# A change to a kernel

A Trainium2 kernel in raw Bass. Each change is traced through the code before it is run; then its result is given, and at the end why.

## The inputs

From the reference program:

~~~python
kernel_name = 'mk_metaformer_d4_conv_nchw256_r4_406051'
~~~

The reference program's inputs, by name, type and shape:

~~~text
x: float32 [8, 64, 16, 16]
L0_conv_Wq: float32 [64, 64]
L0_conv_bq: float32 [64]
L0_conv_Wk: float32 [64, 64]
L0_conv_bk: float32 [64]
L0_conv_Wv: float32 [128, 64]
L0_conv_bv: float32 [128]
L0_conv_Wf: float32 [64, 64]
L0_conv_bf: float32 [64]
L0_conv_bn_gamma: float32 [64]
L0_conv_bn_beta: float32 [64]
L0_conv_bn_mean: float32 [64]
L0_conv_bn_var: float32 [64]
L0_ffn_router_w: float32 [8, 64]
L0_ffn_w1: float32 [8, 64, 64]
L0_ffn_b1: float32 [8, 64]
L0_ffn_w2: float32 [8, 64, 64]
L0_ffn_b2: float32 [8, 64]
L1_conv_qkv_w: float32 [192, 64]
L1_conv_qkv_b: float32 [192]
L1_conv_fc_w: float32 [4, 4]
L1_conv_fc_b: float32 [4]
L1_conv_ln_g: float32 [16]
L1_conv_ln_b: float32 [16]
L1_conv_proj_w: float32 [64, 64]
L1_conv_proj_b: float32 [64]
L1_ffn_gate_w: float32 [64, 16]
L1_ffn_gate_b: float32 [16]
L1_ffn_w1: float32 [16, 64, 128]
L1_ffn_w2: float32 [16, 64, 128]
L1_ffn_w3: float32 [16, 128, 64]
L2_conv_phi_w: float32 [24, 256]
L2_conv_phi_b: float32 [24]
L2_conv_rms_w: float32 [256]
L2_conv_alpha_pre: float32 [1]
L2_conv_alpha_post: float32 [1]
L2_conv_alpha_res: float32 [1]
L2_conv_conv_w: float32 [64, 64, 3, 3]
L2_conv_conv_b: float32 [64]
L2_ffn_router_w: float32 [8, 64]
L2_ffn_w1: float32 [8, 64, 64]
L2_ffn_b1: float32 [8, 64]
L2_ffn_w2: float32 [8, 64, 64]
L2_ffn_b2: float32 [8, 64]
L3_conv_codebook: float32 [256, 64]
L3_ffn_gate_w: float32 [64, 8]
L3_ffn_gate_b: float32 [8]
L3_ffn_W1: float32 [8, 64, 128]
L3_ffn_b1: float32 [8, 128]
L3_ffn_W2: float32 [8, 128, 64]
L3_ffn_b2: float32 [8, 64]
~~~

## The kernel

This version passes the check below. Parts that the changes do not touch are left out, as marked.

~~~python
import concourse.bass as bass
from concourse import mybir
from contextlib import ExitStack
B, C, H, W = 8, 64, 16, 16
P = 128
NT = B * H * W // P
HALF = NT // 2
NPIX = H * W
DILS = (1, 2, 4, 8)
PADX = 8
CODES = 256
EPS_C, EPS_T = 1e-6, 1e-5
# ... lines 13 to 16 left out
PACKS = {
    "x": [("xT", P, NT * C)],
    "c0": [("wqkv", P, 256), ("bqkv", P, 256), ("ident", P, P), ("headmask", P, 128),
           ("headmean", P, P), ("blockmask", P, 16), ("wf", P, 64), ("bf", P, 64), ("bng", P, 64), ("bnb", P, 64),
           ("bnm", P, 64), ("bnv", P, 64)],
    "c1": [("xR", P, NT * C)],
    "r": [("rw0", P, 8), ("rw1", P, 16), ("rw2", P, 8), ("rw3", P, 8), ("gb1", P, 16), ("gb3", P, 8),
          ("b1_0", P, 4), ("b1_2", P, 4), ("b1_3", P, 8), ("b2_0", 16, 64), ("b2_2", 16, 64), ("b2_3", 16, 64),
          ("rank8", P, 8), ("rank16", P, 16)],
# ... lines 26 to 32 stand in the diff
    "m2": [("w1_2", P, 512)],
    "m3": [("w1_3", P, 1024), ("w2_3", P, 512)],
}
STAGED = ("m0", "m1", "m2", "m3")
WSCALE = 64.0
CSCALE = 16.0
SPREAD = [0, 2]
DIRECT = [1, 3]
SPLIT = [("r", "rw0"), ("m0", "w1_0"), ("r", "rw1"), ("m1", "w1_1"),
         ("m1", "wu_1"), ("m1", "w2_1"), ("l2", "convw"), ("r", "rw2"), ("m2", "w1_2"), ("l2", "cbT"),
         ("r", "rw3"), ("m3", "w1_3"), ("m3", "w2_3")]
SPLIT_COLS = 512
PACK_OF = {name: pk for pk, name in SPLIT}
HIGHS = ["w1_1", "wu_1", "w2_1", "w1_3", "rw0", "w1_0", "rw1", "rw2", "w1_2", "rw3", "w2_3",
         "convw", "cbT"]
POOL_LOWS = ["convw", "cbT"]
# ... lines 49 to 54 left out
def pack_columns(spec):
    at, where = 0, {}
    for name, rows, cols in spec:
        where[name] = (at, rows, cols)
        at += cols
    return where, at
def metaformer(nc: bass.Bass, dram, codebook, out):
    fp32, fp16, i32, u32 = mybir.dt.float32, mybir.dt.float16, mybir.dt.int32, mybir.dt.uint32
# ... lines 63 to 66 left out
    with ctx:
        def sb(name, shape, dt=fp32):
            return ctx.enter_context(nc.sbuf_tensor(name, shape, dt))
        def sem(name):
            return ctx.enter_context(nc.semaphore(name))
        packs, K = {}, {}
        kvx_mem = sb("kvx_mem", [P, 3 * (NT + 2 * PADX) * 2 * C])
        staged_at = NT * 256
        for pk, spec in PACKS.items():
            where, width = pack_columns(spec)
            if pk in STAGED:
                packs[pk] = kvx_mem[:, staged_at:staged_at + width]
                staged_at += width
            else:
                packs[pk] = sb("pack_" + pk, [P, width])[:, :]
            for name, (at, rows, cols) in where.items():
                K[name] = packs[pk][0:rows, at:at + cols]
        where, width = pack_columns(HALF_PACK)
        packs["half"] = sb("pack_half", [P, width], fp16)[:, :]
        for name, (at, rows, cols) in where.items():
            K[name] = packs["half"][0:rows, at:at + cols]
        at, _, cols = where["sel0"]
        K["sel0_rows"] = packs["half"][0:P, at:at + cols]
        WH, WL = {}, {}
# ... lines 91 to 94 left out
        both = sb("both", [P, 2, NT, C])
        res = both[:, 0, :, :]
        base = sb("base", [P, NT, C])
        xn = sb("xn", [P, NT, C])
# ... lines 99 to 107 left out
        qkv = kvx_mem[:, 0:NT * 256].rearrange("p (t c) -> p t c", c=256)
        big = sb("big", [P, 2 * 2304])
# ... lines 110 to 119 left out
        eg = big[:, 2048:3072].rearrange("p (j n) -> p j n", j=4)
        qkg = big[:, 3072:4096].rearrange("p (j n) -> p j n", j=4)
# ... lines 122 to 125 left out
        q1 = sb("q1", [P, NT, C])
# ... lines 127 to 141 left out
        fq = qC[:, :, :].rearrange("p i (t c) -> p (i t) c", c=C)
        stack = kvx_mem[:, 0:3 * NT * P // 2].bitcast(fp16).rearrange("p (r x t) -> p r x t", r=3, t=P)
# ... lines 144 to 153 left out
        sc = sb("sc", [P, 8])
        cbs = sb("cbs", [P, 64])
        cb2 = big[:, 1024:1024 + CODES]
        code_norm = sb("code_norm", [1, 2, CODES], fp16)
        minus = sb("minus", [1, P], fp16)
        nd = kvx_mem[:, 0:NT * CODES].rearrange("p (a c) -> p a c", a=NT)
# ... lines 160 to 166 stand in the diff
        o1 = sb("o1", [P, NT, 16])
        o2 = sb("o2", [P, NT, 16])
        rm = [sb(f"rm{i}", [P, NT]) for i in range(6)]
        c2 = sb("c2", [P, NT, 32], fp16)
        cT = sb("cT", [P, NT * P], fp16)
        b2s = sb("b2s", [P, 2, 64], fp16)
        DEPTH = 8
        HIGH_LAG, LAG, PLAIN_LAG = 2, 5, 3
        ring = DEPTH * 512
        g = kvx_mem[:, 0:ring].rearrange("p (a c) -> p a c", a=DEPTH)
        gw = kvx_mem[:, ring:2 * ring].rearrange("p (a c) -> p a c", a=DEPTH)
        gh = kvx_mem[:, 2 * ring:5 * ring // 2].bitcast(fp16).rearrange("p (a c) -> p a c", a=DEPTH)
        gl = kvx_mem[:, 5 * ring // 2:3 * ring].bitcast(fp16).rearrange("p (a c) -> p a c", a=DEPTH)
        acc_out = big[:, 0:512].rearrange("p (a n) -> p a n", a=2)
# ... lines 181 to 187 stand in the diff
            "norm_begun kvn_out heads_ready gate_out gmax_ready gexp_ready gated wf_in wf_out "
            "logits_out sub_ready exp_ready comb_ready comb_T comb_act comb_vec b2_ready "
            "h_out act_out cb_out weighted out_added pair_weighed pair_folded routed b2_both acc_copied acc_T skip_added unit_high unit_low_vec unit_low_pool second_out acc_in "
# ... lines 191 to 197 stand in the diff
        TRN = [x for x in SPL if x != "ln4"]
        units = [m["E"] * m["D2"] // P for m in MOE]
        first_unit = [chunks * sum(units[:m]) for m in range(4)]
        def spreads(m):
            return chunks * sum(units[a] for a in SPREAD if a < m)
        def added_before(m):
# ... lines 204 to 209 left out
        AFTER_MOE = ("ln2", "ln4", "ln6")
# ... lines 211 to 213 left out
        slots = [big[:, 768 * n:768 * n + 768] for n in range(6)] + \
                [pool_prod[:, 768 * n:768 * n + 768] for n in range(3)]
        logit_slots = slots[0:8] + [slots[8]] * 4
        PITCH = (NT + PADX) * C
        queries = kvx_mem[:, 0:NT * C].rearrange("p (x c) -> p x c", c=C)
        def rows3(r, a, x):
            at = PITCH * (1 + 2 * (1, 0, 2).index(r) + a) + C * x
            return kvx_mem[:, at:at + NT * C].rearrange("p (x c) -> p x c", c=C)
        def planes(first, count, tiles, c0, c1):
            plane = first[:, 0:tiles, c0:c1]
            (part, parts), tile, one = plane.ap
            return bass.AP(plane.tensor, plane.offset, [[part, parts], [PITCH, count], tile, one])
        def taps(r, i, a, c0, c1):
            first = rows3(r, a, -DILS[i])[:, :, c0:c1]
            (part, parts), (tile, tiles), (one, cols) = first.ap
            return bass.AP(first.tensor, first.offset,
                           [[part, parts], [DILS[i] * tile, 3], [tile, tiles], [one, cols]])
        @block.sync
# ... lines 232 to 237 stand in the diff
                sp.dma_start(out[:, t, :], res[:, t, :]).then_inc(S["stored"], 16)
            sp.wait_ge(S["stored"], 16 * chunks)
        @block.gpsimd
        def _(pool):
            def scale_weights(names):
                for name in names:
                    pool.wait_ge(loaded[PACK_OF[name]], 16)
# ... lines 245 to 247 left out
            def weight_lows(names):
                for name in names:
# ... lines 250 to 252 left out
                    for at in range(0, cols, SPLIT_COLS):
                        part = slice(at, min(at + SPLIT_COLS, cols))
                        last = nc.gpsimd.tensor_tensor(WL[name][:, part], K[name][:, part], WH[name][:, part],
                                                       ALU.subtract)
# ... lines 257 to 269 left out
            pool.wait_ge(loaded["c0"], 16)
            nc.gpsimd.tensor_tensor(center[:, :], center[:, :], K["ident"], ALU.add).then_inc(S["center_set"], 1)
            nc.gpsimd.tensor_scalar(negid, K["ident"], -1 / WSCALE, 1.0, ALU.mult, ALU.mult)\
# ... lines 273 to 275 left out
            def unit_lows(m):
                for k in range(chunks * units[m]):
                    if low_on_pool(m, k):
                        n = first_unit[m] + k
                        pool.wait_ge(S["unit_high"], added_before(m) + k + 1)
                        nc.gpsimd.tensor_tensor(gl[:, n % DEPTH, :], gw[:, n % DEPTH, :], gh[:, n % DEPTH, :],
                                                ALU.subtract).then_inc(S["unit_low_pool"], 1)
            def plain_lows():
                pool.wait_ge(S["routed"], 1)
                for k in range(chunks * units[3]):
                    if low_on_pool(3, k):
                        n = first_unit[3] + k
                        pool.wait_ge(S["unit_high"], added_before(3) + k + 1)
                        nc.gpsimd.tensor_tensor(gl[:, n % DEPTH, :], g[:, n % DEPTH, :], gh[:, n % DEPTH, :],
                                                ALU.subtract).then_inc(S["unit_low_pool"], 1)
            pool.wait_ge(S["b2_ready"], 1)
            scale_weights(["convw", "cbT"])
            weight_lows(["convw", "cbT"])
# ... lines 294 to 299 left out
            nc.gpsimd.tensor_tensor(cb2, K["cbT"], K["cbT"], ALU.mult).then_inc(S["cb_sq"], 1)
            pool.wait_ge(S["post_ready"], 1)
            nc.gpsimd.tensor_tensor(base[:, :, :], res[:, :, :],
                                    cbs[:, :].unsqueeze(1).broadcast_to([P, NT, C]), ALU.add)\
                .then_inc(S["bias_added"], 1)
            pool.wait_ge(S["bias_added"], 1)
# ... lines 306 to 316 stand in the diff
            for pk in ("c0", "half", "c1", "m0", "l1", "m2", "w2"):
                act.dma_start(packs[pk], dram[pk]).then_inc(loaded[pk], 16)
            def high(name, c, src=xn):
                act.wait_ge(S["src_ready"], chunks * SPL.index(name) + c + 1)
                nc.scalar.activation(xt[:, 4 * c:4 * c + 4, 0, :], src[:, 4 * c:4 * c + 4, :], ACT.Copy)\
                    .then_inc(S["high_ready"], 1)
            def split(name, between=None):
                src = {"stk": stk, "fln": fx}.get(name, xn)
                for c in range(2 if name in AFTER_MOE else 0, chunks):
                    high(name, c, src)
                if between:
                    between()
                if name in TRN:
                    act.wait_ge(S["halves_T"], 2 * TRN.index(name) + 1)
                    nc.scalar.activation(xs[:, 0:1024], bank[6][:, :].bitcast(fp16), ACT.Copy)\
                        .then_inc(S["chan_act"], 1)
            def copy_out(m, c):
# ... lines 334 to 337 left out
                nc.scalar.activation(acc_out[:, c % 2, :], bank[6 + c % 2][:, 0:256], ACT.Copy)\
                    .then_inc(S["acc_copied"], 1)
            def channels_in(half, where):
                act.wait_ge(S["res_T"], half + 1)
                nc.scalar.activation(x_channels[:, 512 * half:512 * half + 512], bank[where][:, :], ACT.Copy)\
# ... lines 343 to 346 left out
            def moe(m):
                cfg = MOE[m]
                E = cfg["E"]
# ... lines 350 to 354 left out
                if m in SPREAD:
                    act.wait_ge(S["comb_T"], 2 * SPREAD.index(m) + 1)
                    nc.scalar.activation(cT[0:2 * E, 0:1024], bank[4][0:2 * E, :].bitcast(fp16), ACT.Copy)\
# ... lines 358 to 406 left out
            def weight_high(name):
                act.wait_ge(loaded[PACK_OF[name]], 16)
                nc.scalar.activation(WH[name], K[name], ACT.Copy, scale=WSCALE).then_inc(S["weight_high"], 1)
# ... lines 410 to 421 left out
            nc.scalar.activation(x_channels[:, 0:512], bank[6][:, :], ACT.Copy).then_inc(S["x_chan"], 1)
            act.wait_ge(S["centred"], 1)
            nc.scalar.activation(wc[:, :], bank[5][:, 0:256], ACT.Copy).then_inc(S["wc_in"], 1)
            act.wait_ge(S["x_T"], 2)
            nc.scalar.activation(x_channels[:, 512:1024], bank[7][:, :], ACT.Copy).then_inc(S["x_chan"], 1)
# ... lines 427 to 450 left out
            nc.scalar.activation(K["qkvw"], bank[0][:, 0:192], ACT.Copy).then_inc(S["wq_in"], 1)
            low_pieces_in(8, 12)
            split("ln1")
            act.wait_ge(loaded["r"], 16)
# ... lines 455 to 458 left out
            for n, (i, r) in enumerate(SHIFTS):
                act.wait_ge(S["shift_out"], n + 1)
                nc.scalar.activation(planes(rows3(r, 0, 0), 2, NT, 16 * i, 16 * i + 16),
                                     bank[4 + n % 4][:, :].rearrange("p (a x c) -> p a x c", a=2, c=16),
                                     ACT.Copy).then_inc(S["shift_in"], 1)
# ... lines 464 to 467 left out
            split("stk")
# ... lines 469 to 472 left out
            split("fln")
            split("ln3")
            moe(1)
            load_table(ACT.Exp)
            split("ln4")
            for x in range(NT):
                if x == 8:
                    act.wait_ge(S["cz_ready"], 1)
                    nc.scalar.activation(hx[:, 8:24], co[:, 8:24], ACT.Exp).then_inc(S["ce_ready"], 1)
                    nc.scalar.activation(hx[:, 0:8], co[:, 0:8], ACT.Exp, scale=-1.0).then_inc(S["ce_ready"], 1)
                act.wait_ge(S["stack_T"], x + 1)
                nc.scalar.activation(stack[:, :, x, :], bank[2 + x % 4][:, 0:3 * P].rearrange("p (r t) -> p r t", r=3),
                                     ACT.Copy).then_inc(S["stack_act"], 1)
            act.wait_ge(S["post_ready"], 1)
            for h in range(2):
                act.wait_ge(S["conv_out"], h + 1)
                nc.scalar.activation(fx[:, 8 * h:8 * h + 8, :], bank[h][:, :].rearrange("p (x c) -> p x c", c=C),
                                     ACT.Copy, scale=sc[:, 5:6]).then_inc(S["conv_scaled"], 1)
            split("ln5")
            moe(2)
            def squares(h):
                nc.scalar.activation(fq[:, 8 * h:8 * h + 8, :], xn[:, 8 * h:8 * h + 8, :], ACT.Square)\
                    .then_inc(S["z_squared"], 1)
            squares(0)
            load_table(ACT.Exp)
            split("ln6", between=lambda: squares(1))
            for x in range(NT):
                act.wait_ge(S["zz_ready"], x // 8 + 1)
                act.wait_ge(S["dot_out"], x // 2 + 1)
# ... lines 502 to 507 stand in the diff
        def _(dve):
            V = nc.vector
            steps = [0]
            def seq(ins):
                steps[0] += 1
                ins.then_inc(S["vec_step"], 1)
                dve.wait_ge(S["vec_step"], steps[0])
            def bc(ap, n):
                return ap.unsqueeze(len(ap.shape)).broadcast_to(list(ap.shape) + [n])
            def row(ap, n):
                return ap.unsqueeze(1).broadcast_to([ap.shape[0], n] + list(ap.shape[1:]))
# ... lines 519 to 532 left out
            def low(name, c, src=xn):
                t = slice(4 * c, 4 * c + 4)
                dve.wait_ge(S["high_ready"], chunks * SPL.index(name) + c + 1)
                V.tensor_tensor(xt[:, t, 1, :], src[:, t, :], xt[:, t, 0, :], ALU.subtract)\
                    .then_inc(S["low_ready"], 1)
            def split(name):
                src = {"stk": stk, "fln": fx}.get(name, xn)
                for c in range(2 if name in AFTER_MOE else 0, chunks):
                    low(name, c, src)
                if name in TRN:
                    dve.wait_ge(S["halves_T"], 2 * TRN.index(name) + 2)
                    V.tensor_copy(xs[:, 1024:2048], bank[7][:, :].bitcast(fp16)).then_inc(S["chan_vec"], 1)
# ... lines 545 to 553 left out
            def moments(x0, x1, eps):
                st, t = bst[:, x0:x1, :], slice(x0, x1)
                V.tensor_tensor(mean[:, t], st[:, :, 1], st[:, :, 4], ALU.add)
                V.tensor_tensor(gap[:, t], st[:, :, 1], st[:, :, 4], ALU.subtract)
# ... lines 558 to 567 left out
            def early_norm(step):
# ... lines 569 to 606 left out
                else:
                    x = slice(4 * (step - 22), 4 * (step - 22) + 4)
                    V.tensor_tensor(xn[:, x, :], xn[:, x, :], bc(rstd[:, x], C), ALU.mult).then_inc(S["src_ready"], 1)
# ... lines 610 to 612 left out
            def code_distance(h):
                t = slice(8 * h, 8 * h + 8)
                dve.wait_ge(S["z_squared"], h + 1)
                seq(V.tensor_reduce(zz[:, t], fq[:, t, :], AX, ALU.add))
                V.tensor_scalar_mul(zz[:, t], zz[:, t], -1.0).then_inc(S["zz_ready"], 1)
# ... lines 618 to 630 left out
            def routing(m):
                cfg = MOE[m]
                E = cfg["E"]
# ... lines 634 to 647 left out
                for h, ((L, _, _, _, _), d) in enumerate(zip(A, D)):
                    dve.wait_ge(S["vec_step"], steps[0] - 1 + h)
                    V.tensor_tensor(L, L, bc(d[0], E), ALU.subtract).then_inc(S["sub_ready"], 1)
# ... lines 651 to 723 left out
            def turned_units(m):
# ... lines 725 to 733 left out
                def add_skip(c):
                    t = slice(4 * c, 4 * c + 4)
                    V.tensor_tensor(res[:, t, :], res[:, t, :], xn[:, t, :], ALU.add).then_inc(S["skip_added"], 1)
# ... lines 737 to 870 left out
            def plain_units(m):
                N, n0 = chunks * units[m], first_unit[m]
                for k in range(N + PLAIN_LAG):
                    if k < N and not low_on_pool(m, k):
                        n = n0 + k
                        dve.wait_ge(S["unit_high"], added_before(m) + k + 1)
                        V.tensor_tensor(gl[:, n % DEPTH, :], g[:, n % DEPTH, :], gh[:, n % DEPTH, :],
                                        ALU.subtract).then_inc(S["unit_low_vec"], 1)
                    if k >= PLAIN_LAG:
                        add_output(m, k - PLAIN_LAG)
            def mix_weights():
                dve.wait_ge(loaded["l1"], 16)
# ... lines 883 to 886 left out
                    last = V.tensor_tensor(mix[q, :], mix[q, :], K["ident"][q, 64 * h:64 * h + 64], ALU.add)
# ... lines 888 to 900 left out
            def phi_sums():
                dve.wait_ge(loaded["l2"], 16)
# ... lines 903 to 905 left out
            dve.wait_ge(loaded["x"], 16)
# ... lines 907 to 913 left out
            dve.wait_ge(loaded["c0"], 16)
# ... lines 915 to 975 left out
            dve.wait_ge(loaded["c1"], 16)
# ... lines 977 to 986 left out
            dve.wait_ge(loaded["r"], 16)
# ... lines 988 to 1027 left out
            for r in range(3):
                V.tensor_tensor(lg[:, :, r, :].rearrange("p a (s x) -> p a s x", s=3),
                                bank[r][:, 0:384].rearrange("p (a s x) -> p a s x", a=8, s=3),
                                lm[:, :].rearrange("p (a x) -> p a x", a=8).unsqueeze(2).broadcast_to([P, 8, 3, 16]),
                                ALU.subtract).then_inc(S["att_sub"], 1)
# ... lines 1033 to 1108 left out
            V.tensor_reduce(xsum[:, :], xn[:, :, :].rearrange("p x c -> p c x"), AX, ALU.add).then_inc(S["xsum_ready"], 1)
# ... lines 1110 to 1116 left out
            dve.wait_ge(S["norm_out"], 1)
            seq(V.tensor_scalar_mul(code_norm[:, 0, :], bank[1][0:1, 0:CODES], WSCALE ** -2))
            V.scalar_tensor_tensor(code_norm[:, 1, :], bank[1][0:1, 0:CODES], WSCALE ** -2, code_norm[:, 0, :],
                                   ALU.mult, ALU.subtract).then_inc(S["norm_set"], 1)
# ... lines 1121 to 1123 left out
            dve.wait_ge(S["ce_ready"], 2)
            M = hx[:, 8:24].rearrange("p (a b) -> p a b", b=4)
            MT = hx[:, 8:24].rearrange("p (a b) -> p b a", b=4)
            for step in range(40):
# ... lines 1128 to 1139 left out
                elif step == 5:
                    V.tensor_scalar_mul(cbs[:, :], K["convb"], sc[:, 3:4]).then_inc(S["post_ready"], 1)
# ... lines 1142 to 1146 left out
            dve.wait_ge(S["conv_added"], 1)
            seq(V.scalar_tensor_tensor(res[:, :, :], xn[:, :, :], sc[:, 4:5], base[:, :, :], ALU.mult, ALU.add))
# ... lines 1149 to 1151 left out
            for n in range(HALF):
                if n == 1:
                    code_distance(1)
                for x in (2 * n, 2 * n + 1):
                    dve.wait_ge(S["nd_ready"], x + 1)
                    V.max(mx8[:, x, :], nd[:, x, :]).then_inc(S["max_ready"], 1)
                for x in (2 * n, 2 * n + 1):
                    dve.wait_ge(S["max_ready"], x + 1)
# ... lines 1160 to 1167 stand in the diff
            rsqrt(rstd[:, 0:NT], veps[:, 0:NT], NT)
            normed(res, 0, NT)
            dve.wait_ge(S["src_ready"], chunks * SPL.index("ln7") + chunks)
            split("ln7")
            moe(3)
        @block.tensor
        def _(pe):
            T = nc.tensor
            ident = K["ident"]
            def transposed(name):
                for j in range(2):
                    if name in AFTER_MOE:
                        pe.wait_ge(S["acc_in"], chunks * SPREAD.index(AFTER_MOE.index(name)) + 3 + j)
                    for x in range(8):
                        if x % 4 == 0:
                            pe.wait_ge(S["low_ready"], chunks * SPL.index(name) + 2 * j + x // 4 + 1)
                        mm = T.transpose(bank[6 + j][:, :].bitcast(fp16)[:, P * x:P * x + P],
                                         xt[:, 8 * j + x, :, :].rearrange("p a c -> p (a c)"), K["identh"])
                    mm.then_inc(S["halves_T"], 1)
            def chan_ready(name):
                pe.wait_ge(S["chan_act"], TRN.index(name) + 1)
                pe.wait_ge(S["chan_vec"], TRN.index(name) + 1)
# ... lines 1190 to 1192 left out
            def keep_warm(n, unused=7):
                for _ in range(n):
                    T.matmul(bank[unused][:, :], xs[:, 0:P], xs[:, 0:512], start=True, stop=True)
            def warm_for_norm(s, n):
                pe.wait_ge(S["norm_begun"], s + 1)
                keep_warm(n, unused=2)
# ... lines 1199 to 1205 left out
            def residual_transposed(half, where):
                for i in range(4):
# ... lines 1208 to 1213 left out
                    mm = T.transpose(bank[where][:, P * i:P * i + P], res[:, t:t + 2, :], ident)
                mm.then_inc(S["res_T"], 1)
            def project_raw(n):
# ... lines 1217 to 1222 left out
                for h in range(2):
                    q = slice(64 * h, 64 * h + 64)
                    mm = T.matmul(bank[2 * (n % 3) + h][:, 0:192], x_channels[q, P * n:P * n + P], K["qkvw"][q, :],
                                  start=True, stop=True)
                mm.then_inc(S["kv1_out"], 1)
            def moe(m):
                cfg = MOE[m]
                E, U = cfg["E"], units[m]
# ... lines 1231 to 1235 left out
                def first(k):
# ... lines 1237 to 1247 left out
                    for name, dst in names:
                        T.matmul(dst[:, :], WH[name][:, P * un:P * un + P], x, start=True, stop=False)
                        mm = T.matmul(dst[:, :], WL[name][:, P * un:P * un + P], x, start=False, stop=True)
                    mm.then_inc(S["h_out"], 1)
# ... lines 1252 to 1257 left out
                def second(k):
                    n, c, un = n0 + k, k // U, k % U
                    out_bank, at = (bank[4 + k // 2 % 4], 256 * (k % 2)) if m == 1 else (bank[4 + k % 4], 0)
# ... lines 1261 to 1269 left out
                    for part, a in ((gh, 0), (gl, 1)):
# ... lines 1271 to 1273 left out
                        for t in range(4):
                            for b, w in ((0, WH), (1, WL)):
                                mm = T.matmul(out_bank[:, at + 64 * t:at + 64 * t + 64],
# ... lines 1277 to 1281 left out
                    mm.then_inc(S["second_out"], 1)
                def tile_pairs(ap):
                    return ap.rearrange("p (u h k) -> p h u k", h=2, k=P)
                def turned_second(k):
# ... lines 1286 to 1296 left out
                    for h in range(2):
                        mm = T.matmul(acc[64 * h:64 * h + 64, 0:256], K[f"w2_{m}"][:, 64 * un:64 * un + 64],
                                      tile_pairs(gw[:, n % DEPTH, :])[:, h], start=False, stop=(un == U - 1),
                                      skip_group_check=True)
                    mm.then_inc(S["second_out"], 1)
                def turn_back(c):
                    done = SPREAD.index(m) * chunks + c
                    pe.wait_ge(S["acc_copied"], done + 1)
                    for u in range(2):
                        mm = T.transpose(bank[6 + c % 2][:, 256 + P * u:256 + P * u + P],
                                         acc_out[:, c % 2, P * u:P * u + P], ident)
                    mm.then_inc(S["acc_T"], 1)
# ... lines 1309 to 1311 left out
                else:
                    split_weights(f"w1_{m}")
                    pe.wait_ge(loaded["w2"], 16)
                for x in range(NT):
                    mm = project(bank[5][:, E * x:E * x + E], x, f"rw{m}")
                mm.then_inc(S["logits_out"], 1)
# ... lines 1318 to 1320 left out
                if m in SPREAD:
                    for j in range(2):
                        pe.wait_ge(S["comb_ready"], 2 * SPREAD.index(m) + j + 1)
                        for x in range(8):
                            mm = T.transpose(bank[4 + j][0:2 * E, :].bitcast(fp16)[:, P * x:P * x + P],
                                             c2[:, 8 * j + x, 0:2 * E], K["identh"])
                        mm.then_inc(S["comb_T"], 1)
# ... lines 1328 to 1375 left out
            pe.wait_ge(loaded["c0"], 16)
            pe.wait_ge(loaded["x"], 16)
            for j in range(2):
                for i in range(4):
                    mm = T.transpose(bank[6 + j][:, P * i:P * i + P],
                                     K["xT"][:, P * (4 * j + i):P * (4 * j + i) + P], ident)
                mm.then_inc(S["x_T"], 1)
# ... lines 1383 to 1386 left out
            def whole_weights(n):
                name, piece, where = LOW_PIECES[n]
                pe.wait_ge(loaded[PACK_OF[name]], 16)
# ... lines 1390 to 1398 left out
            for n in range(8):
# ... lines 1400 to 1403 left out
                for h in range(2):
                    q = slice(64 * h, 64 * h + 64)
                    mm = T.matmul(bank[2 * (n % 3) + h][:, 0:256], x_channels[q, P * n:P * n + P], wc[q, :],
                                  start=True, stop=True)
                mm.then_inc(S["qkv_out"], 1)
            pe.wait_ge(loaded["half"], 16)
# ... lines 1410 to 1416 left out
            for j in range(4):
                if j % 2 == 0:
                    pe.wait_ge(S["qk_normed"], j // 2 + 1)
                for e in range(2):
                    for h in range(2):
                        tt = 2 * (2 * j + e) + h
                        for a in range(2):
                            q = slice(64 * h + 32 * a, 64 * h + 32 * a + 32)
                            mm = T.matmul(bank[4][q, 64 * j:64 * j + 64], qkv[:, tt, 64 + 32 * a:96 + 32 * a],
                                          qkv[:, tt, 128 + 64 * a:192 + 64 * a], start=(j == 0 and e == 0),
                                          stop=(j == 3 and e == 1), skip_group_check=True)
            mm.then_inc(S["kv_out"], 1)
            pe.wait_ge(S["weight_low_act"], 4)
            for i in range(HALF):
                if i % 4 == 0:
                    pe.wait_ge(S["qk_normed"], 3 + i // 4)
                mm = T.transpose(bank[6 + i // 4][:, P * (i % 4):P * (i % 4) + P],
                                 q1[:, 2 * i:2 * i + 2, :], ident)
                if i % 4 == 3:
                    mm.then_inc(S["q_T"], 1)
# ... lines 1437 to 1440 left out
            for n, (bd, b0) in enumerate(((bdg, 2), (bdc, 0))):
# ... lines 1442 to 1444 left out
                for j in range(4):
                    mm = T.matmul(bank[b0 + j // 2][:, 256 * (j % 2):256 * (j % 2) + 256], bd[:, j, :, :].rearrange("p a c -> p (a c)"),
                                  qC[:, 2 * j:2 * j + 2, :], start=True, stop=True)
                    if j % 2 == 1:
                        mm.then_inc(S["gate_out"], 1)
# ... lines 1450 to 1456 left out
            for j in range(2):
                for x in range(8):
                    for h in range(2):
                        q = slice(64 * h, 64 * h + 64)
                        mm = T.matmul(bank[2 + j][q, 64 * x:64 * x + 64],
                                      qkg[q, :, :].rearrange("p j (y x) -> p (j y) x", x=W)[:, :, 8 * j + x],
                                      wfs[q, :], start=False, stop=True, skip_group_check=True)
                mm.then_inc(S["wf_out"], 1)
            pe.wait_ge(loaded["l1"], 16)
# ... lines 1466 to 1482 left out
            for n, (i, r) in enumerate(SHIFTS):
                if n >= 4:
                    pe.wait_ge(S["shift_in"], n - 3)
                at = P * (2 * i + r // 2)
# ... lines 1487 to 1489 left out
            for n, r in enumerate(SUMMED_BY_TENSOR):
# ... lines 1491 to 1493 left out
                for c in range(8):
                    for e, part in enumerate(parts):
                        mm = T.matmul(bank[r][:, width * e:width * e + width], ident,
                                      part.rearrange("p (a c q) -> p a c q", c=8, q=48)[:, :, c, :],
                                      start=(c == 0 and e == 0), stop=(c == 7), skip_group_check=True)
                mm.then_inc(S["logit_summed"], 1)
            keep_warm(17, unused=3)
            for m in range(11):
                pe.wait_ge(S["value_product"], m + 1)
                for s in range(3):
                    mm = T.matmul(bank[2 + m // 3][:, 0:256], ident, slots[m % 9][:, 256 * s:256 * s + 256],
                                  start=(m % 3 == 0 and s == 0), stop=((m % 3 == 2 or m == 10) and s == 2))
                mm.then_inc(S["tap_row_summed"], 1)
            for name, weight, done in (("stk", "mix", "mix_out"), ("fln", "projs", "proj_out")):
                if name == "stk":
                    keep_warm(6, unused=6)
                else:
                    pe.wait_ge(S["fsq_ready"], 1)
                    keep_warm(12, unused=2)
                transposed(name)
                chan_ready(name)
                for x in range(NT):
                    mm = project(bank[x // 8][:, 64 * (x % 8):64 * (x % 8) + 64], x, weight)
                mm.then_inc(S[done], 1)
# ... lines 1518 to 1522 left out
            for x in range(NT):
# ... lines 1524 to 1527 left out
                if x == 1:
                    pe.wait_ge(S["cb_sq"], 1)
                    T.matmul(bank[1][0:1, 0:CODES], K["first64"], cb2, start=True, stop=True)\
                        .then_inc(S["norm_out"], 1)
# ... lines 1532 to 1541 left out
            split_weights("convw")
            pe.wait_ge(S["norm_set"], 1)
            for h in range(2):
                T.matmul(bank[h][:, :], zrow[:, 0:P], zrow[:, :], start=True, stop=False, skip_group_check=True)
            for x in range(NT):
                pe.wait_ge(S["stack_act"], x + 1)
                for x0, x1 in ((max(x - 1, 0), min(x + 2, 8)), (max(x - 1, 8), min(x + 2, NT))):
# ... lines 1549 to 1551 left out
                    for r in range(3):
                        for w in (WH, WL):
                            taps = w["convw"][:, 192 * r + 64 * (x0 - x + 1):192 * r + 64 * (x1 - x + 1)]
                            mm = T.matmul(dst, stack[:, r, x, :], taps, start=False, stop=(x == NT - 1),
                                          skip_group_check=True)
                if x in (8, NT - 1):
                    mm.then_inc(S["conv_out"], 1)
            warm_for_norm(5, 18)
            transposed("ln5")
            moe(2)
            warm_for_norm(6, 14)
            transposed("ln6")
# ... lines 1564 to 1569 stand in the diff
                for x in (2 * n, 2 * n + 1):
                    dst = bank[n % 4][:, 256 * (x % 2):256 * (x % 2) + 256]
                    for a in range(2):
                        T.matmul(dst, minus[:, :], code_norm[:, a, :], start=(a == 0), stop=False)
# ... lines 1574 to 1579 stand in the diff
def kernel(**inputs):
    import numpy as np
    import concourse.bacc as bacc
    from concourse.bass_utils import run_bass_kernel_spmd
    v = {k: np.asarray(a) for k, a in inputs.items()}
    two = lambda a: np.concatenate([a, a], axis=0)
    every = lambda a: np.broadcast_to(a, (P,) + a.shape)
    x = v["x"]
    parts = {"ident": np.eye(P, dtype=np.float32)}
    parts["xT"] = x.reshape(2, 4, C, 2, P).transpose(4, 1, 3, 0, 2).reshape(P, NT * C)
    parts["xR"] = x.transpose(0, 2, 3, 1).reshape(P, NT * C)
    parts["wqkv"] = two(np.concatenate([v["L0_conv_Wq"].T, v["L0_conv_Wk"].T, v["L0_conv_Wv"].T], axis=1))
    parts["bqkv"] = every(np.concatenate([v["L0_conv_bq"], v["L0_conv_bk"], v["L0_conv_bv"]]))
    head = np.arange(64) // 8
    parts["headmask"] = two((head[:, None] == np.arange(128)[None, :] // 16).astype(np.float32))
    parts["headmean"] = (np.arange(P)[:, None] // 8 == np.arange(P)[None, :] // 8).astype(np.float32) / np.float32(8)
    parts["wf"] = two(v["L0_conv_Wf"].T)
    for name, src in (("bf", "bf"), ("bng", "bn_gamma"), ("bnb", "bn_beta"), ("bnm", "bn_mean"), ("bnv", "bn_var")):
        parts[name] = every(v["L0_conv_" + src])
    parts["rank8"] = every(np.arange(8, 0, -1, dtype=np.float32))
    parts["rank16"] = every(np.arange(16, 0, -1, dtype=np.float32))
# ... lines 1601 to 1606 left out
    parts["rw1"], parts["gb1"] = two(v["L1_ffn_gate_w"]), every(v["L1_ffn_gate_b"])
# ... lines 1608 to 1610 left out
    parts["rw3"], parts["gb3"] = two(v["L3_ffn_gate_w"]), every(v["L3_ffn_gate_b"])
# ... lines 1612 to 1615 left out
    parts["qkvw"], parts["qkvb"] = two(v["L1_conv_qkv_w"].T), every(v["L1_conv_qkv_b"])
    b, y = np.arange(P) // H, np.arange(P) % H
    shift = [(b[:, None] == b[None, :]) & (y[:, None] == y[None, :] + r * d) for d in DILS for r in (-1, 1)]
    parts["shift"] = np.stack(shift, axis=1).astype(np.float32).reshape(P, 8 * P)
    parts["fcrep"] = two(np.repeat(v["L1_conv_fc_w"].T, 16, axis=0))
    parts["fcb"] = every(np.repeat(v["L1_conv_fc_b"], 16))
    ch = np.arange(64) % 16
    parts["fcmask"] = two((ch[:, None] == ch[None, :]).astype(np.float32))
# ... lines 1624 to 1629 stand in the diff
    parts["phib"] = every(v["L2_conv_phi_b"])
    parts["alpha"] = every(np.concatenate([np.repeat(v["L2_conv_alpha_" + n], k)
                                           for n, k in (("pre", 4), ("post", 4), ("res", 16))]))
    parts["convw"] = two(v["L2_conv_conv_w"].transpose(1, 2, 3, 0)[:, :, ::-1, :].reshape(64, 576))
    parts["convb"] = every(v["L2_conv_conv_b"])
    parts["cbT"] = two(v["L3_conv_codebook"].T)
    parts["first64"] = (np.arange(P) < 64).astype(np.float32)[:, None]
    parts["blockmask"] = (np.arange(P)[:, None] // 8 == np.arange(16)[None, :]).astype(np.float32)
    parts["identh"] = np.eye(P)
    parts["rowshift"] = np.concatenate([(b[:, None] == b[None, :]) & (y[:, None] == y[None, :] + r)
                                        for r in (-1, 0, 1)], axis=1)
    for name, E, per, size in (("sel0", 8, 2, 1.0), ("sel3", 8, 1, 1.0)):
        expert = np.arange(E // per * P) // (P // per)
        parts[name] = (np.tile(np.arange(E), 2)[:, None] == expert[None, :]) * size
    def pack(spec, dtype):
        where, width = pack_columns(spec)
        a = np.zeros((P, width), dtype)
        for name, (at, rows, cols) in where.items():
            a[0:rows, at:at + cols] = parts[name].astype(dtype) if dtype != np.float32 else parts[name]
# ... lines 1649 to 1651 left out
    for pk, spec in PACKS.items():
        arrays["in_" + pk] = pack(spec, np.float32)
    arrays["in_half"] = pack(HALF_PACK, np.float16)
    arrays["in_codebook"] = np.ascontiguousarray(v["L3_conv_codebook"])
    for name, a in arrays.items():
        dram[name[3:]] = nc.dram_tensor(name, a.shape, mybir.dt.from_np(a.dtype), kind="ExternalInput").ap()
    codebook = dram.pop("codebook")
    out = nc.dram_tensor("out_tokens", (P, NT, C), mybir.dt.float32, kind="ExternalOutput").ap()
    metaformer(nc, dram, codebook, out)
    r = run_bass_kernel_spmd(nc, [arrays], core_ids=[0])
    tokens = r.results[0]["out_tokens"]
    return tokens.reshape(B, H, W, C).transpose(0, 3, 1, 2)
~~~

## The check

Each version is built for the chip and then run in the instruction-level simulator with its race detector on. The run must end, and the outputs must be finite and agree with the reference within bounds. A version can fail by a data race, a semaphore race, a deadlock, NaN or inf, wrong values, a read of memory that it has not written, or a refusal by the build. The simulator fills memory that was never written with NaN and refuses most reads of bytes that still belong to an earlier tile.

## Change 1, to the kernel above

~~~diff
--- before.py
+++ after.py
@@ -26,7 +26,8 @@
     "l1": [("qkvw", P, 192), ("qkvb", P, 192), ("shift", P, 8 * P), ("fcrep", P, 4), ("fcb", P, 64), ("fcmask", P, 64),
            ("lng", P, 1), ("lnb", P, P), ("projw", P, 64), ("projb", P, 64)],
     "l2": [("samebatch", P, P), ("phi", 64, 96), ("rms", 64, 4), ("phib", P, 24), ("alpha", P, 24),
-           ("convw", P, 576), ("convb", P, 64), ("cbT", P, CODES), ("first64", P, 1)],
+           ("convw", P, 576), ("convb", P, 64), ("cbT", P, CODES), ("first64", P, 1),
+           ("codes", P, CODES)],
     "w2": [("w2_0", P, 256), ("w2_2", P, 256)],
     "m0": [("w1_0", P, 512)],
     "m1": [("w1_1", P, 2048), ("wu_1", P, 2048), ("w2_1", P, 1024)],
@@ -160,7 +161,11 @@
         mx8 = sb("mx8", [P, NT, 8])
         ix8 = sb("ix8", [P, NT, 8], u32)
         zz = sb("zz", [P, NT])
-        zq = kvx_mem[:, NT * CODES:NT * (CODES + C)].rearrange("p (t c) -> p t c", c=C)
+        zq = kvx_mem[:, 2 * NT * CODES:2 * NT * CODES + NT * C].rearrange("p (t c) -> p t c", c=C)
+        chosen = kvx_mem[:, NT * CODES:2 * NT * CODES].rearrange("p (a c) -> p a c", a=NT)
+        picked = big[:, 1280:1280 + 4 * 512].rearrange("p (a c) -> p a c", a=4)
+        index = sb("index", [P, NT])
+        book = sb("book", [P, 2, C])
         rl = sb("rl", [P, NT, 16])
         rp = sb("rp", [P, NT, 16])
         rk = sb("rk", [P, NT, 16])
@@ -181,7 +186,7 @@
         b2low = sb("b2low", [16, 65])
         b2both = sb("b2both", [16, 64], fp16)
         bank = [ctx.enter_context(nc.psum_tensor(f"bank{i}", [P, 512], fp32)) for i in range(8)]
-        loaded = {pk: sem("loaded_" + pk) for pk in packs}
+        loaded = {pk: sem("loaded_" + pk) for pk in list(packs) + ["book"]}
         S = {n: sem(n) for n in (
             "vec_step src_ready high_ready low_ready halves_T chan_act chan_vec weight_scaled weight_high weight_low_pool weight_low_vec weight_low_act low_difference "
             "consts_set ones_set negid_set mask4_set center_set centred wc_in x_T x_chan wq_centred wq_in res_T res_chan qkv_out qkv_in sq_ready qk_normed q_T q_chan kv_out kv_sq "
@@ -191,7 +196,7 @@
             "logit_product logit_summed value_product tap_row_summed kv1_out kv1_in shift_out shift_in att_sub att_exp mix_set mix_out pb_out pbias_in "
             "cent_ready fsq_ready proj_out "
             "pads_set stack_T stack_act xsum_ready pool_out phis_ready poolT_in co_out cz_ready "
-            "ce_ready post_ready bias_added conv_out conv_scaled conv_added cb_sq norm_out norm_set z_squared zz_ready dot_out nd_ready max_ready idx_ready gathered0 gathered1 gathered2 gathered3 stored").split()}
+            "ce_ready post_ready bias_added conv_out conv_scaled conv_added cb_sq norm_out norm_set z_squared zz_ready dot_out nd_ready max_ready idx_ready index_in code_chosen choice_T choice_in code_out stored").split()}
         block = ctx.enter_context(nc.Block())
         chunks = 4
         SPL = ["ln1", "stk", "fln", "ln3", "ln4", "ln5", "ln6", "ln7"]
@@ -232,6 +237,8 @@
         def _(sp):
             for pk in ("x", "r", "m1", "l2", "m3"):
                 sp.dma_start(packs[pk], dram[pk]).then_inc(loaded[pk], 16)
+            for a in range(2):
+                sp.dma_start(book[:, a, :], codebook[P * a:P * a + P, :]).then_inc(loaded["book"], 16)
             for c in range(chunks):
                 sp.wait_ge(S["out_added"], added_before(3) + units[3] * (c + 1))
                 t = slice(4 * c, 4 * c + 4)
@@ -306,11 +313,12 @@
             pool.wait_ge(S["conv_scaled"], 2)
             nc.gpsimd.tensor_tensor(base[:, :, :], base[:, :, :], fx[:, :, :], ALU.add).then_inc(S["conv_added"], 1)
             for x in range(NT):
-                pool.wait_ge(S["idx_ready"], x + 1)
-                nc.gpsimd.indirect_dma_start(
-                    out=zq[:, x, :], out_offset=None, in_=codebook,
-                    in_offset=bass.IndirectOffsetOnAxis(ap=ix8[:, x, 0:1], axis=0))\
-                    .then_inc(S[f"gathered{x // 4}"], 16)
+                pool.wait_ge(S["idx_ready"], x // 2 * 2 + 2)
+                if x % 2 == 0:
+                    nc.gpsimd.tensor_copy(index[:, x:x + 2], ix8[:, x:x + 2, 0]).then_inc(S["index_in"], 1)
+                pool.wait_ge(S["index_in"], x // 2 + 1)
+                nc.gpsimd.tensor_scalar(chosen[:, x, :], K["codes"], index[:, x:x + 1], 1.0, ALU.is_equal, ALU.mult)\
+                    .then_inc(S["code_chosen"], 1)
             plain_lows()
         @block.scalar
         def _(act):
@@ -502,6 +510,12 @@
                 nc.scalar.activation(nd[:, x, :], bank[x // 2 % 4][:, 256 * (x % 2):256 * (x % 2) + 256],
                                      ACT.Identity, scale=2.0 / WSCALE, bias=zz[:, x:x + 1])\
                     .then_inc(S["nd_ready"], 1)
+            for n in range(8):
+                act.wait_ge(S["choice_T"], n + 1)
+                if n >= 4:
+                    act.wait_ge(S["code_out"], n - 3)
+                nc.scalar.activation(picked[:, n % 4, :], bank[4 + n % 2][:, :], ACT.Copy)\
+                    .then_inc(S["choice_in"], 1)
             split("ln7")
             moe(3)
         @block.vector
@@ -1160,8 +1174,9 @@
                     V.max_index(ix8[:, x, :], mx8[:, x, :], nd[:, x, :]).then_inc(S["idx_ready"], 1)
             for c in range(chunks):
                 t = slice(4 * c, 4 * c + 4)
-                dve.wait_ge(S[f"gathered{c}"], 16 * 4)
-                seq(V.tensor_tensor(zq[:, t, :], zq[:, t, :], xn[:, t, :], ALU.subtract))
+                dve.wait_ge(S["code_out"], 2 * c + 2)
+                seq(V.tensor_tensor(zq[:, t, :], bank[6 + c // 2][:, 256 * (c % 2):256 * (c % 2) + 256]
+                                    .rearrange("p (t c) -> p t c", c=C), xn[:, t, :], ALU.subtract))
                 seq(V.tensor_tensor(zq[:, t, :], zq[:, t, :], xn[:, t, :], ALU.add))
                 seq(V.tensor_tensor(res[:, t, :], res[:, t, :], zq[:, t, :], ALU.add))
                 stats(res, 4 * c, 4 * c + 4, EPS_T, signal=(c == 3))
@@ -1564,6 +1579,25 @@
             chan_ready("ln6")
             split_weights("cbT")
             pe.wait_ge(S["consts_set"], 4)
+            def turn_choice(n):
+                if n >= 2:
+                    pe.wait_ge(S["choice_in"], n - 1)
+                pe.wait_ge(S["code_chosen"], 2 * n + 2)
+                for x in (2 * n, 2 * n + 1):
+                    for a in range(2):
+                        at = 256 * (x % 2) + P * a
+                        mm = T.transpose(bank[4 + n % 2][:, at:at + P], chosen[:, x, P * a:P * a + P], ident)
+                mm.then_inc(S["choice_T"], 1)
+            def pick_codes(n):
+                pe.wait_ge(S["choice_in"], n + 1)
+                for x in (2 * n, 2 * n + 1):
+                    for a in range(2):
+                        at = 256 * (x % 2) + P * a
+                        mm = T.matmul(bank[6 + x // 8][:, 64 * (x % 8):64 * (x % 8) + 64],
+                                      picked[:, n % 4, at:at + P], book[:, a, :], start=(a == 0), stop=(a == 1))
+                mm.then_inc(S["code_out"], 1)
+            pe.wait_ge(loaded["book"], 32)
+            pe.wait_ge(S["chan_vec"], TRN.index("ln6") + 1)
             for n in range(8):
                 if n >= 4:
                     pe.wait_ge(S["nd_ready"], 2 * (n - 3))
@@ -1574,6 +1608,13 @@
                     for w in (WH, WL):
                         mm = T.matmul(dst, xs[:, P * x:P * x + P], w["cbT"], start=False, stop=(w is WL))
                 mm.then_inc(S["dot_out"], 1)
+            for n in range(9):
+                if n < 8:
+                    turn_choice(n)
+                if n >= 1:
+                    pick_codes(n - 1)
+                if n >= 4:
+                    keep_warm(4, unused=0)
             warm_for_norm(7, 16)
             transposed("ln7")
             moe(3)
@@ -1624,6 +1665,7 @@
     parts["lng"] = np.tile(v["L1_conv_ln_g"], 8)[:, None]
     parts["lnb"] = np.broadcast_to(np.tile(v["L1_conv_ln_b"], 8)[:, None], (P, P))
     parts["projw"], parts["projb"] = two(v["L1_conv_proj_w"].T), every(v["L1_conv_proj_b"])
+    parts["codes"] = every(np.arange(CODES, dtype=np.float32))
     parts["samebatch"] = (b[:, None] == b[None, :]).astype(np.float32)
     parts["phi"] = v["L2_conv_phi_w"].reshape(24, 4, 64).transpose(2, 0, 1).reshape(64, 96)
     parts["rms"] = v["L2_conv_rms_w"].reshape(4, 64).T
~~~

### Trace

1. Hunks in order.
- Pack `l2` gains `codes` [P,256].
- `zq` moves to kvx_mem 8192..9216. `chosen` is kvx_mem 4096..8192, `picked` is big 1280..3328, and `index` and `book` are new tensors.
- `loaded` gains `book`. The four `gathered` semaphores go; `index_in`, `code_chosen`, `choice_T`, `choice_in` and `code_out` come.
- SP gets two loads of `book`.
- Pool's gather becomes a copy plus a one-hot compare.
- ACT gets eight copies from banks 4 and 5 into `picked`.
- DVE reads banks 6 and 7 instead of gathered `zq`.
- PE gets `turn_choice`, `pick_codes` and warm matmuls into bank 0.
- The host fills `codes`.

2. `codes`: does Pool read it before it lands? `scale_weights(["convw", "cbT"])` executes `pool.wait_ge(loaded[PACK_OF[name]], 16)`, and PACK_OF gives `l2` for both. The compare comes later on Pool. Closed.

3. `book`: two DMAs share one semaphore, each adding 16. The only wait is 32, the full total. The Trainium skill's page "DMA: Bandwidth & Descriptors" warns that intermediate counts prove nothing while two transfers share a semaphore; no intermediate count is used here. Rows 0..127 go to a=0 and rows 128..255 to a=1, matching the halves of `chosen`.

4. kvx_mem is 3*(16+16)*128 = 12288 columns. `nd` occupies 0..4096, `chosen` 4096..8192, `zq` 8192..9216. The three are disjoint and in bounds. Older users of these columns include `gw` and `gh` of earlier MoEs and staged weights. Pool's first write to `chosen` follows idx_ready 2, which follows nd_ready, then dot_out 1, which PE raises after moe(2). PE's reads of `gw` are behind it. For moe(3), the `gh` writes are behind routing of ln7, hence behind the last `res` update that reads `zq`. Closed on the printed chain.

5. `picked`: big is 4608 wide, so 1280..3328 fits. It starts exactly after `cb2` (1024..1280) and clears `acc_out` (0..512). Names on lines 110-119 are left out. The printed `eg`, `qkg` and slots belong to earlier layers.

6. Pool loop. x=0 waits idx_ready 2, copies two u32 indices to fp32 `index[:, 0:2]` and raises index_in to 1; the compare waits index_in 1. x=1 reuses it. x=8 waits idx_ready 10 and index_in 5. x=15 waits 16 and 8. Each compare reads SBUF only, with a [P,1] scalar, so no PSUM operand reaches Pool. The result is exact 0 or 1, and index values under 256 are exact in fp32.

7. Banks 4 and 5 between PE and ACT. turn_choice(0) waits code_chosen 2, turn_choice(1) waits 4. turn_choice(2) waits choice_in 1, meaning copy 0 from bank 4 is done. turn_choice(7) waits choice_in 6, copy 5 from bank 5. ACT copy n reads bank 4+n%2 after choice_T n+1. Writes and reads of one bank alternate, with no overlap at bank level.

8. `picked` has 4 slots. ACT n=4 waits code_out 1, that is pick_codes(0), the reader of slot 0. n=7 waits code_out 4. PE runs turn(0); turn(1), pick(0); turn(2), pick(1); up to pick(7). pick(0) needs choice_in 1, which needs only choice_T 1. A cycle? ACT n=4 needs pick(0), issued well before turn(4). No cycle there.

9. Could Pool, DVE and PE block each other? DVE runs all max and max_index work before its first code_out wait, so all 16 idx_ready increments arrive without code_out. ACT finishes the 16 `nd` writes from dot_out, and PE finishes all dots before turn_choice(0). No hang.

10. keep_warm writes bank 0 from n=4. The last ACT reads of bank 0 are x=8,9. turn_choice(4) waits code_chosen 10, which implies idx_ready 10 and nd_ready 10. Those reads are over. `xs` is rewritten only after halves_T of ln7, later on PE. Safe.

11. Entry to banks 6 and 7: earlier readers are the ln6 copies to `xs`. `chan_ready("ln6")` waits both, and the added chan_vec wait repeats one. The first write is ordered.

12. Accumulation in pick_codes: bank 6 takes x=0..7, start at a=0 and stop at a=1, groups one after another. The Trainium skill's "PSUM — Partial Sum Buffer" says a first matmul clears bits of the whole bank but not data, so completed groups keep their sums. Values are right: transposed one-hot times `book` gives the chosen row.

13. Exit from banks 6 and 7: DVE chunk c waits `code_out` 2c+2 and reads `bank[6 + c // 2]`. For c=0 the wait is 2: pick(0) and pick(1) done, x=0..3, columns 0..256 of bank 6. PE then executes pick(2) and pick(3), x=4..7, columns 256..512 of the same bank 6, all partitions. What keeps those writes away from the DVE read? pick(2) waits choice_in 3 and pick(3) waits choice_in 4; neither depends on DVE having read the bank. In the other direction DVE has only passed idx_ready 16 in its own order, which says Pool may proceed but not that Pool, PE and ACT have. Nothing orders them.

14. c=1 waits 4: bank 6 is complete and PE is in bank 7, safe. c=2 waits 6 and reads bank 7 columns 0..256 while pick(6) and pick(7), x=12..15, may write columns 256..512. Again no edge. c=3 waits 8, safe.

15. Do disjoint columns help? The same PSUM page states that a TensorE write and a VectorE read in one bank and quadrant at once raise a collision even at disjoint columns, and asks for guards per bank. The bytes do not overlap, so only a bank-level check sees this. By timing, DVE reaches chunk 0 after its sixteenth index, when pick(3) may be long done. Chunk 2 comes after two chunks of sequential DVE work, by which time pick(7) may also be done. An actual overlap is possible but not certain.

16. Space grows by 1024 + 64 + 512 = 1600 bytes per partition, and semaphores by two net. The totals cannot be formed from the printed lines. The growth is small.

17. Weighing: values, ring reuse, loads and progress all close. One fault remains: chunks 0 and 2 read banks 6 and 7 with no order against later pick_codes writes to the same bank. The forecast is a PSUM bank conflict if the detector judges by ordering. The version would pass if only overlap in time counts and the pipeline keeps ahead.

Verdict before the run: it fails with a data race (chance of passing: 42 in 100).

### Result

The version failed with a data race.

~~~text
PsumBankConflict: PSUM bank conflict (core 0): DVE READ(bank6) and the earlier PE WRITE(bank6) both use PSUM bank 6, partitions 0-31, and nothing orders them: the earlier instruction is PE instruction #2409 and engine DVE is only synchronized with PE instructions through #2401.
Prior Instruction I-6605 :  PE Matmult out=[dt.float32@bank6_set+320:[[512, 128], [1, 64]]] in=[dt.float32@book_set+64:[[128, 128], [1, 64]], dt.float32@big_set+2688:[[4608, 128], [1, 128]]] start_tensor_calc=False stop_tensor_calc=True tile_size=(128, 128) tile_position=(0, 0)  update:S[code_out]++1
Current Instruction I-3194 : DVE TensorTensor wait:S[code_out]>=2 out=[dt.float32@kvx_mem_set+8192:[[12288, 128], [1, 256]]] in=[dt.float32@bank6_set:[[512, 128], [1, 256]], dt.float32@xn_set:[[1024, 128], [1, 256]]] op=AluOpType.subtract  update:S[vec_step]++1
~~~

## Trying a fix

Step 13 found it. PE #2409 writes `bank6_set+320` from `big_set+2688`: the last matmul of `pick_codes(2)`. The DVE read at `code_out` >= 2 covers PE only through #2401, the end of `pick_codes(1)`. Step 14's chunk 2 has the same gap on bank 7.

~~~diff
--- before.py
+++ after.py
@@ -1175,5 +1175,5 @@
             for c in range(chunks):
                 t = slice(4 * c, 4 * c + 4)
-                dve.wait_ge(S["code_out"], 2 * c + 2)
+                dve.wait_ge(S["code_out"], 4 * (c // 2) + 4)
                 seq(V.tensor_tensor(zq[:, t, :], bank[6 + c // 2][:, 256 * (c % 2):256 * (c % 2) + 256]
                                     .rearrange("p (t c) -> p t c", c=C), xn[:, t, :], ALU.subtract))
~~~

The waits become 4, 4, 8 and 8, so each bank is complete before DVE reads it; `pick_codes(4)` and later write only bank 7. All eight picks can finish without further DVE work, so no cycle arises. Later writes to banks 6 and 7 follow `low_ready` of ln7. No space or semaphore is added. The remaining risk is a hidden conflict over `big` or a left-out line in moe(3). Chance of passing: 88 in 100.

The patched version passed the check.

The pass confirms that waits of 4, 4, 8 and 8 on `code_out` leave no unordered pair on banks 6 and 7; the patched version was not run on a chip. The patch cures the fault and keeps the change whole. It gives up the overlap of chunk 0 with picks 2 and 3, and of chunk 2 with picks 6 and 7. Giving each chunk its own bank in `pick_codes` is another place to mend; it would need waits for the earlier uses of the two added banks. The forecast's remark on moe(3) rests on left-out lines.

## Why change 1 failed

The deciding rule is per bank and quadrant, not per byte: the Trainium skill's "PSUM — Partial Sum Buffer" states it for the chip. Before the change, DVE read gathered rows from `zq` in SBUF after `gathered{c}` reached 64, so no PE write met that read.

On a chip, any overlap in time would raise `PSUM_COLLISION` and mostly give DVE wrong data. Whether they overlap is not run.

The trace in hindsight. The forecast was right, and step 13 decided it. Step 17 left open whether the detector judges by ordering or by overlap; the message settles that, since it reports missing order. The timing guess in step 15, that pick(3) "may be long done", supports nothing and is not run on a chip. The second pair, in step 14, is the same fault on bank 7; no message names it, and the patched version closes it with the wait for `code_out` 8. Steps 4 and 5 leaned partly on left-out lines about older users of `kvx_mem` and `big`.

To carry over. When a change lets DVE or ACT read part of a PSUM bank after a partial count, check whether PE's later matmuls write other columns of that same bank, and guard by bank and quadrant rather than by column. If results move to other banks, check that those banks' earlier readers are waited for.
